# A change to a kernel

A Trainium2 kernel in raw Bass. Each change is traced through the code before it is run; then its result is given, and at the end why.

## The inputs

The reference program's inputs, by name, type and shape:

~~~text
x: float32 [4, 512, 128]
ctx_768: float32 [4, 32, 96]
mask_BxS2_bf1: bool [4, 32]
g_xattn: float32 [2]
g_ffn: float32 [2]
L0_xattn_Wq: float32 [128, 512]
L0_xattn_Wk: float32 [96, 512]
L0_xattn_Wv: float32 [96, 512]
L0_xattn_Wout: float32 [512, 128]
L0_xattn_bout: float32 [128]
L0_ffn_Wg: float32 [128, 8]
L0_ffn_w1: float32 [128, 512]
L0_ffn_w2: float32 [512, 128]
L1_xattn_Wq: float32 [128, 128]
L1_xattn_Wk: float32 [96, 128]
L1_xattn_Wv: float32 [96, 128]
L1_xattn_Wo: float32 [128, 128]
L1_ffn_Wg: float32 [8, 128]
L1_ffn_routing_bias: float32 [8]
L1_ffn_W1: float32 [8, 341, 128]
L1_ffn_W2: float32 [8, 341, 128]
L1_ffn_W3: float32 [8, 128, 341]
L1_ffn_Ws1: float32 [341, 128]
L1_ffn_Ws2: float32 [341, 128]
L1_ffn_Ws3: float32 [128, 341]
~~~

## The kernel

This version passes the check below. Parts that the changes do not touch are left out, as marked.

~~~python
import concourse.bass as bass
from concourse import mybir
from contextlib import ExitStack
ROWS, D = 128, 128
UNITS, TILES = 4, 16
PER_UNIT = TILES // UNITS
UTOK = ROWS * PER_UNIT
KEYS, CTX = 32, 96
HEADS = (8, 16)
HEAD_DIM = (64, 8)
DFF0 = 512
CH0 = DFF0 // ROWS
EXPERTS = 8
HID = D * 2 * 4 // 3
FULL = HID // ROWS
REST = HID - FULL * ROWS
PACK = ROWS // EXPERTS
PACKED = REST // PACK
ENDS = REST - PACKED * PACK
NG = FULL * (1 + EXPERTS) + PACKED + 1
FIRST_GATED = FULL
GATED = NG - FIRST_GATED
CCOLS = 3 * ROWS
PER_LOAD = 3
LOADS = NG // PER_LOAD
# ... lines 26 to 31 left out
LNS = 3 * UNITS
EPS = 1e-5
F32_EPS = 1.1920928955078125e-07
LOWEST_BF16 = -3.3895313892515355e38
def flamingo_kernel(nc, x, ctx_wk0, wv0, wq0t, wo0, wkv1, square_w, small, bout, mask, ff0, ew,
                    gate_scratch, out):
    f32, f32r, bf16 = mybir.dt.float32, mybir.dt.float32r, mybir.dt.bfloat16
    ALU, ACT, AX = mybir.AluOpType, mybir.ActivationFunctionType, mybir.AxisListType
    ctx = ExitStack()
    with ctx:
        def sb(name, shape, dt=f32):
            return ctx.enter_context(nc.sbuf_tensor(name, shape, dt))
        def sem(name):
            return ctx.enter_context(nc.semaphore(name))
        X = sb("X", [ROWS, TILES, D])
# ... lines 47 to 51 left out
        GH = [sb(f"g{i}_hi", [ROWS, UNITS, HEADS[i] * KEYS], f32r) for i in range(2)]
        GL = [sb(f"g{i}_lo", [ROWS, UNITS, HEADS[i] * KEYS], f32r) for i in range(2)]
        VW = [sb(f"vw{i}", [ROWS, UNITS * HEADS[i] // 4, D]) for i in range(2)]
# ... lines 55 to 62 left out
        SC = [arena[:, UTOK * i:UTOK * (i + 1)] for i in range(6)]
        PTS = arena[:, 6 * UTOK:14 * UTOK].rearrange("p (i c n) -> p i c n", i=2, c=4)
# ... lines 65 to 69 left out
        KB = arena[:, 0:UNITS * UTOK].rearrange("p (u n) -> p u n", u=UNITS)
        VB = VW[1][:].rearrange("p (u c) n -> p u (c n)", u=UNITS)
        PT = [PTS[:, t // 4, t % 4].rearrange("p (c n) -> p c n", c=4) for t in range(8)]
        raw = [ew_raw[:, 0], ew_raw[:, 1]] + [arena[:, 6 * UTOK + n * PER_LOAD * CCOLS:6 * UTOK + (n + 1) * PER_LOAD * CCOLS]
                                              for n in range(3)]
        RAW_OF = (0, 1, 0, 2, 3, 4, 1, 0, 2)
# ... lines 76 to 83 left out
        WB_PACKED, WB_LAST = EXPERTS, EXPERTS + 1
# ... lines 85 to 95 left out
        tg = sb("tg", [ROWS, 4])
# ... lines 97 to 102 left out
        mhalf = sb("mhalf", [ROWS, PER_UNIT])
        rs = sb("rs", [ROWS, LNS + 1, PER_UNIT])
        cmat = sb("cmat", [ROWS, ROWS])
        wq1c = sb("wq1c", [ROWS, D])
# ... lines 107 to 109 left out
        ssum = sb("ssum", [ROWS, 6, HEADS[1]])
        srec = sb("srec", [ROWS, 6, HEADS[1]])
        gl = sb("gl", [ROWS, PER_UNIT, EXPERTS])
        gs = sb("gs", [ROWS, PER_UNIT, EXPERTS])
        ge = sb("ge", [ROWS, PER_UNIT, EXPERTS])
        gq = sb("gq", [ROWS, PER_UNIT, EXPERTS])
        gp = sb("gp", [ROWS, PER_UNIT, EXPERTS])
        gt = sb("gt", [ROWS, PER_UNIT, EXPERTS])
        gr = sb("gr", [ROWS, PER_UNIT, EXPERTS])
        gw = sb("gw", [ROWS, PER_UNIT, EXPERTS])
        go = sb("go", [ROWS, PER_UNIT, EXPERTS])
        g4 = sb("g4", [ROWS, 6, PER_UNIT])
        w0 = sb("w0", [ROWS, 2, PER_UNIT])
        BANK = [ctx.enter_context(nc.psum_tensor(f"bank{i}", [ROWS, 512], f32)) for i in range(8)]
        XT, AUX, OT, OB = BANK[0], BANK[1], BANK[6], BANK[7]
        in_k0, in_wq0, in_wo0, in_wv0 = sem("in_k0"), sem("in_wq0"), sem("in_wo0"), sem("in_wv0")
        in_square, in_kv1, in_small = sem("in_square"), sem("in_kv1"), sem("in_small")
        in_x = [sem(f"in_x{u}") for u in range(UNITS)]
        in_ew = [sem(f"in_ew{n}") for n in range(1 + LOADS)]
        raw_rounded, raw_split = sem("raw_rounded"), sem("raw_split")
        consts = sem("consts")
        wq0_c, wq1_c, w_step, cmat_done = sem("wq0_centred"), sem("wq1_centred"), sem("w_step"), sem("cmat_done")
        w1_ps, w1_hi, w1_lo = sem("w1_ps"), sem("w1_hi_done"), sem("w1_lo_done")
        tanh_done, mask_done = sem("tanh_done"), sem("mask_done")
        k0_ps, v0_ps, k0_sb, v0_sb = sem("k0_ps"), sem("v0_ps"), sem("k0_sb"), sem("v0_sb")
        kv1_ps, kv1_done, kvb_done = sem("kv1_ps"), sem("kv1_done"), sem("kvb_done")
        g_ps = [sem(f"g{i}_ps") for i in range(2)]
        g_hi = [sem(f"g{i}_hi_done") for i in range(2)]
        g_lo = [sem(f"g{i}_lo_done") for i in range(2)]
        vw_ps = [sem(f"vw{i}_ps") for i in range(2)]
        vw_sb = [sem(f"vw{i}_sb") for i in range(2)]
# ... lines 141 to 156 left out
        h0_ps, h0_hi, h0_lo = sem("h0_ps"), sem("h0_hi"), sem("h0_lo")
        gate_ps, gate_sb, gate_step = sem("gate_ps"), sem("gate_sb"), sem("gate_step")
        glT_ps, glT_sb, gl_ps, chain = sem("glT_ps"), sem("glT_sb"), sem("gl_ps"), sem("gate_chain")
        top_sub, top_exp = sem("top_sub"), sem("top_exp")
        gate_sub, gate_exped, w1_done = sem("gate_sub"), sem("gate_exp"), sem("w1_done")
        wT_ps, wT_sb, w_out = sem("wT_ps"), sem("wT_sb"), sem("w_out")
        wb_in = [sem(f"wb_in{i}") for i in range(EXPERTS + 2)]
        h_ps, v_ps, silu_done, act_done = sem("h_ps"), sem("v_ps"), sem("silu_done"), sem("act_done")
        act_hi, act_lo = sem("act_hi_done"), sem("act_lo_done")
        act_gated, sum_sb, last_slot = sem("act_gated"), sem("sum_sb"), sem("last_slot_free")
        stored = sem("stored")
        def xt(u):
            return slice(u * UTOK, (u + 1) * UTOK)
        def heads_of(view, n):
            return view.rearrange("p (h j) -> p h j", h=n)
        LAG_EXP, LAG_SUM, LAG_NORM, LAG_PT, LAG_AV, LAG_RES = 1, 1, 2, 3, 4, 5
        STEPS = TILES + LAG_RES
        TAIL_GLT, TAIL_GLT_SB, TAIL_GL, TAIL_EXP, TAIL_WT = 15, 16, 16, 17, 18
        TAIL_GATES = {17: (0, 1, 2), 18: (3, 4, 5, 6, 7)}
        LN_AT, C_AT = 10, 5
        HBANK = BANK[2:5]
        def unit_ends(t):
            return 0 <= t < TILES and t % PER_UNIT == PER_UNIT - 1
        AHEAD, SUM_AT, BACK_AT, RES_AT, EDGE = 3, 2, 1, 4, 5
        UP = BANK[2:6]
        def hbank(j):
            return UP[2 * j % 4]
        def vbank(j):
            return UP[(2 * j + 1) % 4]
        def gates_of(c):
            if c < FULL * (1 + EXPERTS):
                return c // FULL - 1, ROWS
            return (WB_PACKED, ROWS) if c < NG - 1 else (WB_LAST, EXPERTS * ENDS)
        P_STATS, P_AGGR, P_VAR, P_RSTD, P_NORM, P_XT, P_HI, P_LO = 5, 6, 7, 7, 9, 8, 12, 12
        P_GLT, P_GLT_SB, P_GL, P_EXP, P_WT, P_WT_SB = 10, 14, 12, 17, 18, 22
        GATE_STEPS = (15, 16, 16, 17, 17, 18, 19, 20)
        CHAIN = 12
        block = ctx.enter_context(nc.Block())
        @block.sync
        def _(sp):
# ... lines 197 to 215 left out
            def gate_weights(u):
# ... lines 217 to 220 left out
                for n in range(EXPERTS + 2):
# ... lines 222 to 229 left out
                    else:
                        k = PACK if n == WB_PACKED else ENDS
                        sp.dma_start(wb[n][0:EXPERTS * k, :],
                                     gate_scratch[rows, None, :].to_broadcast([EXPERTS, k, UTOK])).then_inc(wb_in[n], 16)
            for u in range(UNITS + 1):
                if u < UNITS:
# ... lines 236 to 241 left out
        def _(pool):
# ... lines 243 to 252 left out
            def inverse_std(q):
                pool.wait_ge(ln_var, q + 1)
                nc.gpsimd.tensor_tensor(rs[:, q, :], ve[:, q % 2, :], mhalf[:], ALU.pow).then_inc(ln_inv, 1)
            def split_low_0(part):
                w = slice(*PLAIN0[part])
                if part == 0:
                    pool.wait_ge(raw_rounded, 1)
                last = nc.gpsimd.tensor_tensor(ff0l[:, w], raw[0][:, w], ff0h[:, w].bitcast(f32), ALU.subtract)
                if part == 3:
                    last.then_inc(raw_split, 1)
            def split_low(n):
                pool.wait_ge(raw_rounded, n + 1)
                c = slice((n - 1) * PER_LOAD, n * PER_LOAD)
                nc.gpsimd.tensor_tensor(ewl[:, c, :],
                                        raw[RAW_OF[n]][:, 0:PER_LOAD * CCOLS].rearrange("p (c n) -> p c n", c=PER_LOAD),
                                        ewh[:, c, :].bitcast(f32), ALU.subtract).then_inc(raw_split, 1)
            def attention(i):
                nh = HEADS[i]
                for s in range(TILES + LAG_NORM):
                    t = s - LAG_NORM
                    if t >= 0:
                        pool.wait_ge(p_rec[i], t + 1)
                        v = heads_of(SC[t % 6][:, 0:nh * KEYS], nh)
                        nc.gpsimd.tensor_tensor(v, v, srec[:, t % 6, 0:nh, None].to_broadcast([ROWS, nh, KEYS]),
                                                ALU.mult).then_inc(p_norm[i], 1)
                    if s < TILES:
                        pool.wait_ge(s_max[i], s + 1)
                        v = heads_of(SC[s % 6][:, 0:nh * KEYS], nh)
                        nc.gpsimd.tensor_tensor(v, v, smax[:, s % 6, 0:nh, None].to_broadcast([ROWS, nh, KEYS]),
                                                ALU.subtract).then_inc(s_sub[i], 1)
                        if s % PER_UNIT == 1 and 2 * i * UNITS + s // PER_UNIT + 2 <= 3 * UNITS:
                            inverse_std(2 * i * UNITS + s // PER_UNIT + 2)
                    if i == 0 and s in (6, 8, 10, 12):
                        split_low_0(s // 2 - 3)
            def spread(dst, n, u):
                nc.gpsimd.tensor_tensor(
                    heads_of(dst[:, u, :], HEADS[1]),
                    kv1[:, n, None, u * KEYS:(u + 1) * KEYS].to_broadcast([D, HEADS[1], KEYS]),
                    hm_sb[:, :, None].to_broadcast([D, HEADS[1], KEYS]), ALU.mult).then_inc(kvb_done, 1)
            pool.wait_ge(in_square, 16)
            nc.gpsimd.tensor_scalar(cmat[:], ident, 1.0 / D, None, ALU.subtract).then_inc(cmat_done, 1)
            inverse_std(0)
            inverse_std(1)
# ... lines 296 to 306 left out
            def experts(u, j0, j1):
                for j in range(j0, j1):
                    c, r = j % NG, j % 3
                    if c >= FIRST_GATED:
# ... lines 311 to 314 left out
                        nc.gpsimd.tensor_tensor(act[0:rows, r, :], act[0:rows, r, :], wb[n][0:rows, :],
                                                ALU.mult).then_inc(act_gated, 1)
                    if j == P_RSTD and not isinstance(u, int):
                        pool.wait_ge(ln_var, u + (3 * UNITS + 2))
                        nc.gpsimd.tensor_tensor(rs[:, LNS, :], ve[:, 0, :], mhalf[:], ALU.pow).then_inc(ln_rstd, 1)
            experts(0, 0, EDGE)
            with pool.Fori(0, UNITS - 1) as u:
# ... lines 322 to 324 left out
        def _(act_e):
            act_e.dma_start(X[:, 0:PER_UNIT, :], x[0]).then_inc(in_x[0], 16)
            act_e.dma_start(wkv1_sb[:], wkv1).then_inc(in_kv1, 16)
            def round_high(n):
                act_e.wait_ge(in_ew[n], 16)
                if n == 0:
                    nc.scalar.activation(ff0h[:, W20:WG0], raw[0][:, W20:WG0], ACT.Copy)
                    nc.scalar.activation(ff0h[:, WG1:], raw[0][:, WG1:FF0COLS], ACT.Copy).then_inc(raw_rounded, 1)
                else:
                    nc.scalar.activation(ewh[:, (n - 1) * PER_LOAD:n * PER_LOAD, :],
                                         raw[RAW_OF[n]][:, 0:PER_LOAD * CCOLS].rearrange("p (c n) -> p c n", c=PER_LOAD),
                                         ACT.Copy).then_inc(raw_rounded, 1)
            def normalise(tiles):
                act_e.wait_ge(ln_rstd, 1)
                for k in tiles:
                    last = nc.scalar.activation(xn[:, 0, k, :], X[:, k, :], ACT.Identity,
                                                scale=rs[:, LNS, k:k + 1], bias=nmr[:, k:k + 1])
                if k == PER_UNIT - 1:
                    last.then_inc(xn_done, 1)
            def centred_high(part):
                act_e.wait_ge(w1_ps, part + 1)
                w = slice(0, DFF0) if part == 0 else slice(WG0, WG0 + EXPERTS)
                nc.scalar.activation(ff0h[:, w], AUX[:, 0:DFF0 if part == 0 else EXPERTS], ACT.Copy).then_inc(w1_hi, 1)
            def transposed_high(q):
                act_e.wait_ge(xt_ps, q + 1)
                nc.scalar.activation(xth[:, xt(q % UNITS)], XT[:], ACT.Copy).then_inc(xt_hi, 1)
            def gate_weights_out(n):
                act_e.wait_ge(wT_ps, n + 1)
                if not isinstance(n, int):
                    act_e.wait_ge(w_out, n * 16)
                nc.scalar.activation(wT, AUX[0:EXPERTS, :], ACT.Copy).then_inc(wT_sb, 1)
            def gate_exp(n):
                act_e.wait_ge(top_sub, n + 1)
                nc.scalar.activation(ge[:], gq[:], ACT.Exp).then_inc(top_exp, 1)
            def gate_logits_out(n):
                act_e.wait_ge(glT_ps, n + 1)
                nc.scalar.activation(glT, AUX[0:EXPERTS, :], ACT.Copy).then_inc(glT_sb, 1)
            def attention(i):
                nh = HEADS[i]
                nch = nh // 4
                for s in range(TILES + LAG_PT):
                    if s < TILES:
                        act_e.wait_ge(s_ps[i], s + 1)
                        if s >= 6:
                            act_e.wait_ge(pt_ps[i], s - 5)
                        nc.scalar.activation(SC[s % 6][:, 0:nh * KEYS], BANK[2 + s % 2][:, 0:nh * KEYS],
                                             ACT.Copy).then_inc(s_sb[i], 1)
                        if s == 2 if i == 0 and s < PER_UNIT else s % PER_UNIT == 1:
                            transposed_high(2 * i * UNITS + s // PER_UNIT + 1)
                    if i == 1 and s < 3:
                        ffn_tail(UNITS - 1, s)
                    t = s - LAG_EXP
                    if 0 <= t < TILES:
                        u, k = divmod(t, PER_UNIT)
                        if k == 0:
                            act_e.wait_ge(ln_inv, 2 * i * UNITS + u + 1)
                        act_e.wait_ge(s_sub[i], t + 1)
                        nc.scalar.activation(SC[t % 6][:, 0:nh * KEYS], SC[t % 6][:, 0:nh * KEYS], ACT.Exp,
                                             scale=rs[:, 2 * i * UNITS + u, k:k + 1]).then_inc(p_exp[i], 1)
                    if i == 1 and s == TILES + LAG_PT - 1:
                        silu_of(0, 0)
                    t = s - LAG_PT
                    if t >= 0:
                        act_e.wait_ge(pt_ps[i], t + 1)
                        if t >= 8:
                            act_e.wait_ge(o_ps[2 * i], t - 7)
                        nc.scalar.activation(PT[t % 8][:, 0:nch, :],
                                             BANK[4 + t % 2][:, 0:nch * ROWS].rearrange("p (c n) -> p c n", c=nch),
                                             ACT.Copy).then_inc(pt_sb[i], 1)
                    if i == 1 and s in (LN_AT, LN_AT + 1):
                        normalise((0, 1) if s == LN_AT else (2, 3))
                    if i == 0:
                        if s in (C_AT + 1, C_AT + 4):
                            centred_high((s - C_AT) // 4)
                        if s in (2, 3):
                            vw0_out(s - 2)
                        if s == 4:
                            act_e.wait_ge(in_small, 48)
                            nc.scalar.activation(tg[:], gains, ACT.Tanh).then_inc(tanh_done, 1)
                        if s in (5, TILES + 1):
                            round_high(s // TILES)
                    if i == 1 and s == TAIL_GLT_SB:
                        gate_logits_out(0)
                    if i == 1 and s == TAIL_EXP:
                        gate_exp(0)
            def silu_of(u, j):
                act_e.wait_ge(h_ps, u * NG + (j + 1))
                nc.scalar.activation(silu[:, j % 3, :], hbank(j)[:], ACT.Silu).then_inc(silu_done, 1)
            def vw0_out(half):
                act_e.wait_ge(vw_ps[0], half + 1)
                nc.scalar.activation(VW[0][:, 4 * half:4 * half + 4, :],
                                     (AUX, BANK[5])[half][:].rearrange("p (c n) -> p c n", c=4),
                                     ACT.Copy).then_inc(vw_sb[0], 1)
            def ffn_tail(u, part):
                if part == 0:
                    act_e.wait_ge(g_ps[1], u + 1)
                    nc.scalar.activation(GH[1][:, u, :], BANK[5][:], ACT.Copy).then_inc(g_hi[1], 1)
                if part == 2:
                    act_e.wait_ge(vw_ps[1], u + 1)
                    nc.scalar.activation(VW[1][:, 4 * u:4 * u + 4, :], BANK[5][:].rearrange("p (c n) -> p c n", c=4),
                                         ACT.Copy).then_inc(vw_sb[1], 1)
                if part == 1:
                    act_e.wait_ge(o_ps[1], u + 1)
                    if u >= 1:
                        act_e.wait_ge(b_ps[1], u)
                    nc.scalar.activation(oT[:], OT[:], ACT.Copy).then_inc(o1_sb, 1)
# ... lines 431 to 437 left out
            for n in range(2):
                nc.scalar.activation(
                    GH[0][:].rearrange("p b (h i j) -> p b h i j", h=4, i=2)[:, :, :, n, :],
                    BANK[6 + n][:].rearrange("p (h b j) -> p b h j", h=4, b=UNITS), ACT.Copy).then_inc(g_hi[0], 1)
            transposed_high(0)
            attention(0)
            for u in range(UNITS):
                for c in range(CH0):
                    g = u * CH0 + c
                    act_e.wait_ge(h0_ps, g + 1)
                    nc.scalar.activation(acth[:, g % 3, :], HBANK[g % 3][:], ACT.Relu).then_inc(h0_hi, 1)
                    if c < 3 and u:
                        ffn_tail(u - 1, c)
                    if c == 2:
                        transposed_high(UNITS + u + 1)
                    if c in (0, 3) and u * 2 + 2 + c // 3 <= LOADS:
                        round_high(u * 2 + 2 + c // 3)
                act_e.wait_ge(gate_sub, u + 1)
                nc.scalar.activation(ge[:], gq[:], ACT.Exp).then_inc(gate_exped, 1)
            attention(1)
            gate_weights_out(0)
            def high(u, j):
                if j % NG < FIRST_GATED:
                    act_e.wait_ge(act_done, u * NG + (j + 1))
                else:
                    act_e.wait_ge(act_gated, u * GATED + (j // NG * GATED + j % NG - FIRST_GATED + 1))
                nc.scalar.activation(acth[:, j % 3, :], act[:, j % 3, :], ACT.Copy).then_inc(act_hi, 1)
            def sum_out(u):
                act_e.wait_ge(o_ps[3], u + 1)
                nc.scalar.activation(acc, OT[:], ACT.Copy).then_inc(sum_sb, 1)
            def experts(u, j0, j1):
                for j in range(j0, j1):
                    if j >= 1:
                        silu_of(u, j)
# ... lines 472 to 494 left out
        def _(dve):
            count = [0]
            def link(ins):
                count[0] += 1
                ins.then_inc(gate_step, 1)
                dve.wait_ge(gate_step, count[0])
            def norm_stats(q):
                s, u = divmod(q, UNITS)
                if s == 0:
                    dve.wait_ge(in_x[u], 16)
                else:
                    dve.wait_ge(x_new[s - 1], u + 1)
                if q >= 2:
                    dve.wait_ge(ln_inv, q - 1)
                for k in range(PER_UNIT):
                    last = nc.vector.bn_stats(stats[:, k, :], X[:, u * PER_UNIT + k, :])
                last.then_inc(ln_step, 1)
            def norm_aggregate(q):
                dve.wait_ge(ln_step, 2 * q + 1)
                for k in range(PER_UNIT):
                    last = nc.vector.bn_aggr(mv[:, q % 2, k, :], stats[:, k, :])
                last.then_inc(ln_step, 1)
            def norm_variance(q):
                dve.wait_ge(ln_step, 2 * q + 2)
                nc.vector.tensor_scalar(ve[:, q % 2, :], mv[:, q % 2, :, 1], EPS, None, ALU.add).then_inc(ln_var, 1)
            def norm_scale():
                dve.wait_ge(ln_inv, LNS + 1)
                nc.vector.scalar_tensor_tensor(nmr[:], mv[:, LNS % 2, :, 0], -1.0, rs[:, LNS, :],
                                               ALU.mult, ALU.mult).then_inc(ln_rstd, 1)
            def centre_wq0():
                dve.wait_ge(in_wq0, 16)
                nc.vector.reduce_sum(wsum0[:], wq0_sb, AX.X).then_inc(w_step, 1)
                dve.wait_ge(w_step, 1)
                nc.vector.scalar_tensor_tensor(wq0_sb, wsum0[:, :, None].to_broadcast([ROWS, 4, D]), -1.0 / D, wq0_sb,
                                               ALU.mult, ALU.add).then_inc(wq0_c, 1)
            def centre_wq1():
                dve.wait_ge(in_square, 16)
                nc.vector.reduce_sum(wsum1[:, 0:1], wq1_sb, AX.X).then_inc(w_step, 1)
                dve.wait_ge(w_step, 2)
                nc.vector.tensor_scalar(wsum1[:, 1:2], wsum1[:, 0:1], 1.0 / D, None, ALU.mult).then_inc(w_step, 1)
                dve.wait_ge(w_step, 3)
                nc.vector.tensor_scalar(wq1c[:], wq1_sb, wsum1[:, 1:2], float(HEAD_DIM[1]) ** -0.5, ALU.subtract,
                                        ALU.mult).then_inc(wq1_c, 1)
            def centred_low(part):
                dve.wait_ge(w1_hi, part + 1)
                w = slice(0, DFF0) if part == 0 else slice(WG0, WG0 + EXPERTS)
                nc.vector.tensor_tensor(ff0l[:, w], AUX[:, 0:DFF0 if part == 0 else EXPERTS], ff0h[:, w].bitcast(f32),
                                        ALU.subtract).then_inc(w1_lo, 1)
            def spread(col, n=EXPERTS):
                return col.to_broadcast([ROWS, PER_UNIT, n])
            def top_two(u, part):
                if part == 0:
                    dve.wait_ge(gate_ps, u + 1)
                    dve.wait_ge(ln_inv, UNITS + u + 1)
                    nc.vector.tensor_tensor(gl[:], AUX[:, 0:PER_UNIT * EXPERTS].rearrange("p (k e) -> p k e", k=PER_UNIT),
                                            spread(rs[:, UNITS + u, :, None]), ALU.mult).then_inc(gate_sb, 1)
                    dve.wait_ge(gate_sb, u + 1)
                    for k in range(PER_UNIT):
                        last = nc.vector.max(gs[:, k, :], gl[:, k, :])
                    link(last)
                    nc.vector.tensor_tensor(gq[:], gs[:], spread(gs[:, :, 0:1]), ALU.subtract).then_inc(gate_sub, 1)
                if part == 1:
                    dve.wait_ge(gate_exped, u + 1)
                    nc.vector.reduce_sum(g4[:, 1, :], ge[:, :, 0:2], AX.X)
                    link(nc.vector.reduce_sum(g4[:, 0, :], ge[:], AX.X))
                    link(nc.vector.reciprocal(g4[:, 2, :], g4[:, 0, :]))
                if part == 2:
                    link(nc.vector.tensor_tensor(g4[:, 3, :], g4[:, 1, :], g4[:, 2, :], ALU.mult))
                    link(nc.vector.tensor_scalar(g4[:, 4, :], g4[:, 3, :], F32_EPS, None, ALU.max))
                if part == 3:
                    link(nc.vector.reciprocal(g4[:, 5, :], g4[:, 4, :]))
                    link(nc.vector.scalar_tensor_tensor(g4[:, 0, :], g4[:, 3, :], tg[:, 2:3], g4[:, 5, :],
                                                        ALU.mult, ALU.mult))
                    link(nc.vector.tensor_tensor(w0[:, u % 2, :], g4[:, 0, :], rs[:, UNITS + u, :], ALU.mult))
            def weighted_residual(u):
                dve.wait_ge(b_ps[1], u + 1)
                for k in range(PER_UNIT):
                    xk = X[:, u * PER_UNIT + k, :]
                    last = nc.vector.scalar_tensor_tensor(xk, OB[:, k * ROWS:(k + 1) * ROWS], w0[:, u % 2, k:k + 1],
                                                          xk, ALU.mult, ALU.add)
                last.then_inc(x_new[1], 1)
            def ffn_tail(u, c):
                if c == 0:
                    dve.wait_ge(g_hi[1], u + 1)
                    nc.vector.tensor_tensor(GL[1][:, u, :], BANK[5][:], GH[1][:, u, :].bitcast(f32),
                                            ALU.subtract).then_inc(g_lo[1], 1)
                top_two(u, 1 + c)
                if c == 2:
                    weighted_residual(u)
            def transposed_low(q):
                dve.wait_ge(xt_hi, q + 1)
                nc.vector.tensor_tensor(xtl[:, xt(q % UNITS)], XT[:], xth[:, xt(q % UNITS)].bitcast(f32),
                                        ALU.subtract).then_inc(xt_lo, 1)
            def attention(i):
                nh = HEADS[i]
                for s in range(STEPS):
                    q = 2 * i * UNITS + s // PER_UNIT + 1
                    norm_here = s < TILES and s % PER_UNIT == 1 and q + 1 <= 3 * UNITS
                    if s < TILES:
                        dve.wait_ge(s_sb[i], s + 1)
                        if i == 1 and s < 6:
                            dve.wait_ge(p_norm[0], TILES)
                        nc.vector.reduce_max(smax[:, s % 6, 0:nh], heads_of(SC[s % 6][:, 0:nh * KEYS], nh),
                                             AX.X).then_inc(s_max[i], 1)
                    if norm_here:
                        norm_aggregate(q + 1)
                    if i == 1 and s == LN_AT:
                        norm_scale()
                    t = s - LAG_SUM
                    if 0 <= t < TILES:
                        dve.wait_ge(p_exp[i], t + 1)
                        nc.vector.reduce_sum(ssum[:, t % 6, 0:nh], heads_of(SC[t % 6][:, 0:nh * KEYS], nh),
                                             AX.X).then_inc(p_sum[i], 1)
                    if norm_here:
                        norm_variance(q + 1)
                    if 0 <= t < TILES:
                        dve.wait_ge(p_sum[i], t + 1)
                        nc.vector.reciprocal(srec[:, t % 6, 0:nh], ssum[:, t % 6, 0:nh]).then_inc(p_rec[i], 1)
                    if s < TILES and s % PER_UNIT == 2:
                        transposed_low(q)
                    if i == 0 and s in (C_AT + 1, C_AT + 4):
                        centred_low((s - C_AT) // 4)
                    if i == 1 and s < 3:
                        ffn_tail(UNITS - 1, s)
                    if i == 1 and s == STEPS - 1:
                        dve.wait_ge(pt_ps[1], TILES)
                        activation(0, 0)
                    t = s - LAG_RES
                    if unit_ends(t):
                        residual(2 * i, t // PER_UNIT)
                    if s < TILES and s % PER_UNIT == 0 and q + 1 <= 3 * UNITS:
                        norm_stats(q + 1)
                    if i == 1:
                        for part in TAIL_GATES.get(s, ()):
                            top_four(0, part)
            def top_four(n, part):
                def linked(ins, at):
                    ins.then_inc(chain, 1)
                    dve.wait_ge(chain, n * CHAIN + at)
# ... lines 634 to 642 left out
                if part == 2:
                    linked(nc.vector.tensor_tensor(gq[:], gl[:], spread(gs[:, :, 0:1]), ALU.subtract), 3)
                    nc.vector.tensor_tensor(gt[:], gl[:], spread(gs[:, :, 3:4]), ALU.is_gt).then_inc(top_sub, 1)
                    dve.wait_ge(top_sub, n + 1)
                if part == 3:
# ... lines 648 to 661 left out
                if part == 7:
                    linked(nc.vector.reciprocal(g4[:, 2, :], g4[:, 1, :]), 12)
                    if not isinstance(n, int):
                        dve.wait_ge(wT_ps, n)
                    nc.vector.tensor_tensor(gw[:], gp[:], spread(g4[:, 2, :, None]), ALU.mult).then_inc(w1_done, 1)
            def residual(s, u):
                xu = X[:, u * PER_UNIT:(u + 1) * PER_UNIT, :]
                dve.wait_ge(o_ps[s], (u + 1) * PER_UNIT)
                dve.wait_ge(tanh_done, 1)
                nc.vector.scalar_tensor_tensor(xu, BANK[6 + u % 2][:].rearrange("p (k d) -> p k d", k=PER_UNIT),
                                               tg[:, s // 2:s // 2 + 1], xu, ALU.mult, ALU.add).then_inc(x_new[s], 1)
            def activation(u, j):
                dve.wait_ge(v_ps, u * NG + (j + 1))
                dve.wait_ge(silu_done, u * NG + (j + 1))
                nc.vector.tensor_tensor(act[:, j % 3, :], silu[:, j % 3, :], vbank(j)[:],
                                        ALU.mult).then_inc(act_done, 1)
            centre_wq0()
            for q in (0, 1):
# ... lines 680 to 683 left out
            for n in range(2):
# ... lines 685 to 687 left out
                nc.vector.tensor_tensor(v, BANK[6 + n][:].rearrange("p (h b j) -> p b h j", h=4, b=UNITS), w,
                                        ALU.subtract).then_inc(g_lo[0], 1)
            transposed_low(0)
            dve.wait_ge(v0_ps, 1)
# ... lines 692 to 694 left out
            dve.wait_ge(consts, 8)
            nc.vector.tensor_scalar(mask_b[0:1, :], mask_i[:], 1.0, -LOWEST_BF16, ALU.subtract,
                                    ALU.mult).then_inc(mask_done, 1)
            norm_stats(UNITS + 2)
            for u in range(UNITS):
                for c in range(CH0):
                    g = u * CH0 + c
                    dve.wait_ge(h0_hi, g + 1)
                    nc.vector.scalar_tensor_tensor(actl[:, g % 3, :], HBANK[g % 3][:], 0.0,
                                                   acth[:, g % 3, :].bitcast(f32), ALU.max,
                                                   ALU.subtract).then_inc(h0_lo, 1)
                    if c == 0:
                        norm_aggregate(UNITS + u + 2)
                    if c < 3 and u:
                        ffn_tail(u - 1, c)
                    if c == 0:
                        norm_variance(UNITS + u + 2)
                    if c == 2:
                        transposed_low(UNITS + u + 1)
                        top_two(u, 0)
                    if c == CH0 - 1 and u < UNITS - 1:
                        norm_stats(UNITS + u + 3)
            attention(1)
            def prepare(n, j):
                if j == P_STATS:
                    dve.wait_ge(x_new[2], UNITS)
                    for k in range(PER_UNIT):
                        last = nc.vector.bn_stats(stats[:, k, :], X[:, bass.ds(n * PER_UNIT + k, 1), :])
                    last.then_inc(ln_step, 1)
                if j == P_AGGR:
                    for k in range(PER_UNIT):
                        last = nc.vector.bn_aggr(mv[:, 0, k, :], stats[:, k, :])
                    last.then_inc(ln_step, 1)
                if j == P_VAR:
                    dve.wait_ge(ln_step, n * 2 + (6 * UNITS + 2))
                    nc.vector.tensor_scalar(ve[:, 0, :], mv[:, 0, :, 1], EPS, None, ALU.add).then_inc(ln_var, 1)
                if j in (P_NORM, P_NORM + 1):
                    dve.wait_ge(ln_rstd, n + 1)
# ... lines 733 to 738 left out
                if j == P_LO:
                    dve.wait_ge(xt_hi, n + (3 * UNITS + 1))
                    xs = bass.ds(n * UTOK, UTOK)
                    nc.vector.tensor_tensor(xtl[:, xs], XT[:], xth[:, xs].bitcast(f32), ALU.subtract).then_inc(xt_lo, 1)
                for part, at in enumerate(GATE_STEPS):
                    if j == at:
                        top_four(n, part)
            def expert_residual(u):
                dve.wait_ge(b_ps[3], u + 1)
                xu = X[:, bass.ds(u * PER_UNIT, PER_UNIT), :]
                nc.vector.scalar_tensor_tensor(xu, OB[:].rearrange("p (k d) -> p k d", k=PER_UNIT), tg[:, 3:4], xu,
                                               ALU.mult, ALU.add).then_inc(x_new[3], 1)
            def experts(u, j0, j1):
                for j in range(j0, j1):
# ... lines 753 to 764 left out
            def low(u, j):
                dve.wait_ge(act_hi, u * NG + (j + 1))
                nc.vector.tensor_tensor(actl[:, j % 3, :], act[:, j % 3, :], acth[:, j % 3, :].bitcast(f32),
                                        ALU.subtract).then_inc(act_lo, 1)
            experts(0, 0, EDGE)
            with dve.Fori(0, UNITS - 1) as u:
# ... lines 771 to 775 left out
        def _(pe):
            def product(out_, hi_lo, moving):
                (h, l), (mh, ml) = hi_lo, moving
                nc.tensor.matmul(out_, h, mh, start=True, stop=False)
                nc.tensor.matmul(out_, h, ml, start=False, stop=False)
                return nc.tensor.matmul(out_, l, mh, start=False, stop=True)
# ... lines 782 to 795 left out
            def transpose_back(u):
                pe.wait_ge(o1_sb, u + 1)
                if u >= 1:
                    pe.wait_ge(x_new[1], u)
                else:
                    pe.wait_ge(x_new[0], UNITS)
                for k in range(PER_UNIT):
                    last = nc.tensor.transpose(OB[:, k * ROWS:(k + 1) * ROWS], oT[:, k * ROWS:(k + 1) * ROWS],
                                               ident)
                last.then_inc(b_ps[1], 1)
            def attention(i, begin_next):
                nh = HEADS[i]
                nch, cols = nh // 4, nh * KEYS
                for s in range(TILES + LAG_AV):
                    if s < TILES:
                        u = s // PER_UNIT
                        if s % PER_UNIT == 0:
                            pe.wait_ge(xt_lo, 2 * i * UNITS + u + 1)
                            if i == 1:
                                pe.wait_ge(g_lo[1], u + 1)
                        if s >= 2:
                            pe.wait_ge(s_sb[i], s - 1)
                        tok = slice(s * ROWS, (s + 1) * ROWS)
                        bank = BANK[2 + s % 2][:, 0:cols]
                        nc.tensor.matmul(bank, xth[:, tok], GH[i][:, u, :], start=True, stop=False)
                        nc.tensor.matmul(bank, xth[:, tok], GL[i][:, u, :], start=False, stop=False)
                        last = nc.tensor.matmul(bank, xtl[:, tok], GH[i][:, u, :], start=False, stop=(i == 0))
                        if i == 1:
                            last = nc.tensor.matmul(
                                bank, first_row[:],
                                mask_b[:, u * KEYS:(u + 1) * KEYS].rearrange("p (h j) -> p h j", h=1).to_broadcast([ROWS, nh, KEYS]),
                                start=False, stop=True)
                        last.then_inc(s_ps[i], 1)
                    t = s - LAG_PT
                    if t in (0, 1):
                        pe.wait_ge(vw_sb[i], t + 1 if i == 0 else UNITS)
                    if 0 <= t < TILES:
                        pe.wait_ge(p_norm[i], t + 1)
                        if t >= 2:
                            pe.wait_ge(pt_sb[i], t - 1)
                        for c in range(nch):
                            last = nc.tensor.transpose(BANK[4 + t % 2][:, c * ROWS:(c + 1) * ROWS],
                                                       SC[t % 6][:, c * ROWS:(c + 1) * ROWS], ident)
                        last.then_inc(pt_ps[i], 1)
                    t = s - LAG_AV
                    if 0 <= t < TILES:
                        u, k = divmod(t, PER_UNIT)
                        pe.wait_ge(pt_sb[i], t + 1)
                        if k == 0 and u >= 2:
                            pe.wait_ge(x_new[2 * i], u - 1)
                        elif t == 0 and i == 1:
                            pe.wait_ge(x_new[1], UNITS)
                        o = BANK[6 + u % 2][:, k * ROWS:(k + 1) * ROWS]
                        for c in range(nch):
                            last = nc.tensor.matmul(o, PT[t % 8][:, c, :], VW[i][:, u * nch + c, :],
                                                    start=(c == 0), stop=(c == nch - 1))
                        last.then_inc(o_ps[2 * i], 1)
                    begin_next(s)
                    if s < TILES and (s == 1 if i == 0 and s < PER_UNIT else s % PER_UNIT == 0):
                        transpose_x(2 * i * UNITS + s // PER_UNIT + 1)
            def make_kv0(w, bank, done):
                for h in range(4):
                    last = nc.tensor.matmul(bank[:, h * ROWS:(h + 1) * ROWS], w[0:CTX, h * ROWS:(h + 1) * ROWS],
                                            ctx_sb, start=True, stop=True)
                last.then_inc(done, 1)
# ... lines 861 to 907 left out
                product(HBANK[g % 3][:], (ff0h[:, w], ff0l[:, w]), (xth[:, xt(u)], xtl[:, xt(u)])).then_inc(h0_ps, 1)
            def down0(g):
                u, c = divmod(g, CH0)
                pe.wait_ge(h0_lo, g + 1)
                if c == 0:
                    if u >= 1:
                        pe.wait_ge(o1_sb, u)
                    else:
                        pe.wait_ge(x_new[0], UNITS)
                w = slice(W20 + c * D, W20 + (c + 1) * D)
                nc.tensor.matmul(OT[:], ff0h[:, w], acth[:, g % 3, :], start=(c == 0), stop=False)
                nc.tensor.matmul(OT[:], ff0h[:, w], actl[:, g % 3, :], start=False, stop=False)
                return nc.tensor.matmul(OT[:], ff0l[:, w], acth[:, g % 3, :], start=False, stop=(c == CH0 - 1))
            def gate_logits(u):
                if u >= 1:
                    pe.wait_ge(gate_sb, u)
                w = slice(WG0, WG0 + EXPERTS)
                for k in range(PER_UNIT):
                    tok = slice(u * UTOK + k * ROWS, u * UTOK + (k + 1) * ROWS)
                    last = product(AUX[:, k * EXPERTS:(k + 1) * EXPERTS], (xth[:, tok], xtl[:, tok]),
                                   (ff0h[:, w], ff0l[:, w]))
                last.then_inc(gate_ps, 1)
            def make_g1(u):
                pe.wait_ge(kvb_done, 2 * u + 1)
                if u >= 1:
                    pe.wait_ge(vw_sb[1], u)
                if u == 0:
                    pe.wait_ge(wq1_c, 1)
                nc.tensor.matmul(BANK[5][:], wq1c[:], KB[:, u, :], start=True, stop=True).then_inc(g_ps[1], 1)
            def make_vw1(u):
                pe.wait_ge(kvb_done, 2 * u + 2)
                pe.wait_ge(g_lo[1], u + 1)
                for c in range(4):
                    last = nc.tensor.matmul(BANK[5][:, c * ROWS:(c + 1) * ROWS], VB[:, u, c * ROWS:(c + 1) * ROWS],
                                            wo1_sb, start=True, stop=True)
                last.then_inc(vw_ps[1], 1)
            def centre_w1(part):
                if part == 0:
                    pe.wait_ge(in_ew[0], 16)
                    pe.wait_ge(cmat_done, 1)
                    pe.wait_ge(vw_sb[0], 1)
                else:
                    pe.wait_ge(w1_lo, 1)
                w = slice(0, DFF0) if part == 0 else slice(WG0, WG0 + EXPERTS)
                nc.tensor.matmul(AUX[:, 0:DFF0 if part == 0 else EXPERTS], cmat[:], raw[0][:, w], start=True,
                                 stop=True).then_inc(w1_ps, 1)
            def begin_ffn(s):
                if s in (1, 2):
                    make_vw0(s - 1)
                if s in (C_AT, C_AT + 3):
                    centre_w1((s - C_AT) // 3)
                if s >= TILES + LAG_AV - 3:
                    up0(s - (TILES + LAG_AV - 3))
# ... lines 961 to 1014 left out
            def experts(u, j0, j1, last_up):
                for j in range(j0, j1):
                    if j + AHEAD <= last_up:
                        up(u, j + AHEAD)
                    if j == NG + BACK_AT:
                        back(u)
                    down(u, j)
                    if not isinstance(u, int):
                        prepare(u + 1, j)
            def back(u):
                pe.wait_ge(sum_sb, u + 1)
                pe.wait_ge(x_new[2], UNITS)
                for k in range(PER_UNIT):
                    last = nc.tensor.transpose(OB[:, k * ROWS:(k + 1) * ROWS], acc[:, k * ROWS:(k + 1) * ROWS], ident)
                last.then_inc(b_ps[3], 1)
            def gate_logits_t(n):
                w = slice(WG1, FF0COLS)
                xs = bass.ds(n * UTOK, UTOK)
                pe.wait_ge(xt_lo, n + (3 * UNITS + 1))
                product(AUX[:], (ff0h[:, w], ff0l[:, w]), (xth[:, xs], xtl[:, xs])).then_inc(glT_ps, 1)
            def gate_logits_back(n):
                for k in range(PER_UNIT):
                    last = nc.tensor.transpose(XT[:, k * EXPERTS:(k + 1) * EXPERTS],
                                               glT[:, k * ROWS:(k + 1) * ROWS], square_sb[0:EXPERTS, 0:EXPERTS])
                last.then_inc(gl_ps, 1)
            def gate_weights_t(n):
                pe.wait_ge(w1_done, n + 1)
                for k in range(PER_UNIT):
                    last = nc.tensor.transpose(AUX[0:EXPERTS, k * ROWS:(k + 1) * ROWS], gw[:, k, :], ident)
                last.then_inc(wT_ps, 1)
            def prepare(n, j):
                if j == P_XT:
                    pe.wait_ge(xn_done, n + 1)
                    for k in range(PER_UNIT):
                        last = nc.tensor.transpose(XT[:, k * ROWS:(k + 1) * ROWS], xn[:, 0, k, :], ident)
                    last.then_inc(xt_ps, 1)
                if j == P_GLT:
                    gate_logits_t(n)
                if j == P_GL:
                    gate_logits_back(n)
                if j == P_WT:
                    gate_weights_t(n)
# ... lines 1057 to 1079 left out
def kernel(**inputs):
# ... lines 1081 to 1084 left out
    def rows(w, n):
        out = np.zeros((n * ROWS, w.shape[1]), w.dtype)
        out[:w.shape[0]] = w
        return out.reshape(n, ROWS, w.shape[1]).transpose(1, 0, 2).reshape(ROWS, -1)
# ... lines 1089 to 1096 left out
    def hidden_rows(shared, routed):
        w = np.concatenate([shared[None], routed])
        w = np.concatenate([w, np.zeros((1 + EXPERTS, 1, D), w.dtype)], axis=1)
        return w[idx[..., 0], idx[..., 1]]
# ... lines 1101 to 1123 left out
    args = {k: nc.dram_tensor(k + "_dram", v.shape, mybir.dt.from_np(v.dtype), kind="ExternalInput").ap()
            for k, v in arrays.items()}
    scratch = nc.dram_tensor("gate_scratch", (UNITS * EXPERTS, UTOK), mybir.dt.float32, kind="Internal").ap()
    out = nc.dram_tensor("out_dram", (UNITS, ROWS, PER_UNIT, D), mybir.dt.float32, kind="ExternalOutput").ap()
# ... lines 1128 to 1132 left out
~~~

## The check

Each version is built for the chip and then run in the instruction-level simulator with its race detector on. The run must end, and the outputs must be finite and agree with the reference within bounds. A version can fail by a data race, a semaphore race, a deadlock, NaN or inf, wrong values, a read of memory that it has not written, or a refusal by the build. The simulator fills memory that was never written with NaN and refuses most reads of bytes that still belong to an earlier tile.

## Change 1, to the kernel above

~~~diff
--- before.py
+++ after.py
@@ -122,6 +122,9 @@
         w0 = sb("w0", [ROWS, 2, PER_UNIT])
         BANK = [ctx.enter_context(nc.psum_tensor(f"bank{i}", [ROWS, 512], f32)) for i in range(8)]
         XT, AUX, OT, OB = BANK[0], BANK[1], BANK[6], BANK[7]
+        fl, fs = (AUX[:, n * PER_UNIT * EXPERTS:(n + 1) * PER_UNIT * EXPERTS].rearrange("p (k e) -> p k e", k=PER_UNIT)
+                  for n in (1, 2))
+        f4 = AUX[:, 3 * PER_UNIT * EXPERTS:3 * PER_UNIT * EXPERTS + 4 * PER_UNIT].rearrange("p (i k) -> p i k", i=4)
         in_k0, in_wq0, in_wo0, in_wv0 = sem("in_k0"), sem("in_wq0"), sem("in_wo0"), sem("in_wv0")
         in_square, in_kv1, in_small = sem("in_square"), sem("in_kv1"), sem("in_small")
         in_x = [sem(f"in_x{u}") for u in range(UNITS)]
@@ -174,6 +177,7 @@
         TAIL_GLT, TAIL_GLT_SB, TAIL_GL, TAIL_EXP, TAIL_WT = 15, 16, 16, 17, 18
         TAIL_GATES = {17: (0, 1, 2), 18: (3, 4, 5, 6, 7)}
         LN_AT, C_AT = 10, 5
+        TOP_STEPS = 9
         HBANK = BANK[2:5]
         def unit_ends(t):
             return 0 <= t < TILES and t % PER_UNIT == PER_UNIT - 1
@@ -450,10 +454,11 @@
                         ffn_tail(u - 1, c)
                     if c == 2:
                         transposed_high(UNITS + u + 1)
+                    if c == 2:
+                        act_e.wait_ge(gate_sub, u + 1)
+                        nc.scalar.activation(ge[:], gq[:], ACT.Exp).then_inc(gate_exped, 1)
                     if c in (0, 3) and u * 2 + 2 + c // 3 <= LOADS:
                         round_high(u * 2 + 2 + c // 3)
-                act_e.wait_ge(gate_sub, u + 1)
-                nc.scalar.activation(ge[:], gq[:], ACT.Exp).then_inc(gate_exped, 1)
             attention(1)
             gate_weights_out(0)
             def high(u, j):
@@ -546,26 +551,27 @@
                 if part == 0:
                     dve.wait_ge(gate_ps, u + 1)
                     dve.wait_ge(ln_inv, UNITS + u + 1)
-                    nc.vector.tensor_tensor(gl[:], AUX[:, 0:PER_UNIT * EXPERTS].rearrange("p (k e) -> p k e", k=PER_UNIT),
+                    nc.vector.tensor_tensor(fl, AUX[:, 0:PER_UNIT * EXPERTS].rearrange("p (k e) -> p k e", k=PER_UNIT),
                                             spread(rs[:, UNITS + u, :, None]), ALU.mult).then_inc(gate_sb, 1)
                     dve.wait_ge(gate_sb, u + 1)
                     for k in range(PER_UNIT):
-                        last = nc.vector.max(gs[:, k, :], gl[:, k, :])
+                        last = nc.vector.max(fs[:, k, :], fl[:, k, :])
                     link(last)
-                    nc.vector.tensor_tensor(gq[:], gs[:], spread(gs[:, :, 0:1]), ALU.subtract).then_inc(gate_sub, 1)
+                    link(nc.vector.tensor_copy(g4[:, 0, :], fs[:, :, 0]))
+                    nc.vector.tensor_tensor(gq[:], fs, spread(g4[:, 0, :, None]), ALU.subtract).then_inc(gate_sub, 1)
                 if part == 1:
                     dve.wait_ge(gate_exped, u + 1)
-                    nc.vector.reduce_sum(g4[:, 1, :], ge[:, :, 0:2], AX.X)
-                    link(nc.vector.reduce_sum(g4[:, 0, :], ge[:], AX.X))
-                    link(nc.vector.reciprocal(g4[:, 2, :], g4[:, 0, :]))
+                    nc.vector.reduce_sum(f4[:, 1, :], ge[:, :, 0:2], AX.X)
+                    link(nc.vector.reduce_sum(f4[:, 0, :], ge[:], AX.X))
+                    link(nc.vector.reciprocal(g4[:, 2, :], f4[:, 0, :]))
                 if part == 2:
-                    link(nc.vector.tensor_tensor(g4[:, 3, :], g4[:, 1, :], g4[:, 2, :], ALU.mult))
-                    link(nc.vector.tensor_scalar(g4[:, 4, :], g4[:, 3, :], F32_EPS, None, ALU.max))
+                    link(nc.vector.tensor_tensor(f4[:, 2, :], f4[:, 1, :], g4[:, 2, :], ALU.mult))
+                    link(nc.vector.tensor_scalar(f4[:, 3, :], f4[:, 2, :], F32_EPS, None, ALU.max))
                 if part == 3:
-                    link(nc.vector.reciprocal(g4[:, 5, :], g4[:, 4, :]))
-                    link(nc.vector.scalar_tensor_tensor(g4[:, 0, :], g4[:, 3, :], tg[:, 2:3], g4[:, 5, :],
+                    link(nc.vector.reciprocal(g4[:, 5, :], f4[:, 3, :]))
+                    link(nc.vector.scalar_tensor_tensor(f4[:, 0, :], f4[:, 2, :], tg[:, 2:3], g4[:, 5, :],
                                                         ALU.mult, ALU.mult))
-                    link(nc.vector.tensor_tensor(w0[:, u % 2, :], g4[:, 0, :], rs[:, UNITS + u, :], ALU.mult))
+                    link(nc.vector.tensor_tensor(w0[:, u % 2, :], f4[:, 0, :], rs[:, UNITS + u, :], ALU.mult))
             def weighted_residual(u):
                 dve.wait_ge(b_ps[1], u + 1)
                 for k in range(PER_UNIT):
@@ -578,7 +584,6 @@
                     dve.wait_ge(g_hi[1], u + 1)
                     nc.vector.tensor_tensor(GL[1][:, u, :], BANK[5][:], GH[1][:, u, :].bitcast(f32),
                                             ALU.subtract).then_inc(g_lo[1], 1)
-                top_two(u, 1 + c)
                 if c == 2:
                     weighted_residual(u)
             def transposed_low(q):
@@ -709,9 +714,14 @@
                         ffn_tail(u - 1, c)
                     if c == 0:
                         norm_variance(UNITS + u + 2)
+                    if c == 1:
+                        top_two(u, 0)
                     if c == 2:
                         transposed_low(UNITS + u + 1)
-                        top_two(u, 0)
+                        top_two(u, 1)
+                    if c == 3:
+                        top_two(u, 2)
+                        top_two(u, 3)
                     if c == CH0 - 1 and u < UNITS - 1:
                         norm_stats(UNITS + u + 3)
             attention(1)
@@ -920,7 +930,7 @@
                 return nc.tensor.matmul(OT[:], ff0l[:, w], acth[:, g % 3, :], start=False, stop=(c == CH0 - 1))
             def gate_logits(u):
                 if u >= 1:
-                    pe.wait_ge(gate_sb, u)
+                    pe.wait_ge(gate_step, u * TOP_STEPS)
                 w = slice(WG0, WG0 + EXPERTS)
                 for k in range(PER_UNIT):
                     tok = slice(u * UTOK + k * ROWS, u * UTOK + (k + 1) * ROWS)
~~~

### Trace

1. The diff, hunk by hunk.
- New views in AUX (BANK[1]): `fl` and `fs`, [128,4,8] each, and `f4`, [128,4,4].
- `TOP_STEPS = 9`.
- ACT: the Exp of `gq` into `ge` moves from after the chunk loop to c == 2.
- DVE `top_two`: the logits, maxima and four statistics move from `gl`, `gs`, `g4` to `fl`, `fs`, `f4`; one linked copy into `g4[:, 0, :]` is added.
- DVE `ffn_tail` loses `top_two(u, 1 + c)`.
- The DVE loop calls part 0 at c == 1, part 1 at c == 2, parts 2 and 3 at c == 3.
- PE `gate_logits` waits `gate_step >= u * TOP_STEPS` instead of `gate_sb >= u`.

2. Extents. PER_UNIT * EXPERTS = 32. Matmuls write AUX columns 0:32, `fl` is 32:64, `fs` 64:96, and `f4` 96:112 as four rows of four. All lie inside the 512 fp32 columns of one bank, and none overlap. The elements are fp32, so the Trainium skill's PSUM page on 4-byte engine writes is met.

3. Do any DVE instructions take two tensor inputs from PSUM? The Trainium skill's PSUM page says the second would be read as zeros.
- `fl` = AUX times `rs`: one.
- `max` reads `fl` only; the copy reads `fs` only.
- `gq` = `fs` minus `g4[:, 0]`: one, because the maximum was copied to SBUF.
- Both `reduce_sum` calls read `ge` in SBUF.
- `reciprocal(g4[:, 2, :], f4[:, 0, :])`: one.
- `f4[:, 2]` = `f4[:, 1]` times `g4[:, 2]`: one. The `tensor_scalar` reads `f4[:, 2]`: one.
- `g4[:, 5]` from `f4[:, 3]`: one. The `scalar_tensor_tensor` takes `f4[:, 2]` from PSUM, `tg` and `g4[:, 5]` from SBUF. `w0` takes `f4[:, 0]` and `rs`.
No instruction has two.

4. Is each new location written before it is read? `fl` is followed by `dve.wait_ge(gate_sb, u + 1)`. The four `max` calls end in `link(last)`, the copy in its own link. `f4[:, 1]` is unlinked, but the following `reduce_sum` on the same FIFO engine is linked, and `f4[:, 1]` is first read after that link and the reciprocal's. `f4[:, 2]`, `f4[:, 3]`, `g4[:, 5]` and `f4[:, 0]` are each linked before use. The old row `f4[:, 0]` (sum of exponentials) is replaced only after its reciprocal was linked. The arithmetic is the former one, row for row.

5. The count. Part 0 links twice (max, copy), part 1 twice, part 2 twice, part 3 three times: 2 + 2 + 2 + 3 = 9. `count[0]` reaches 9, 18, 27, 36 after units 0 to 3. `gate_logits(1)` waits 9, `gate_logits(2)` 18, `gate_logits(3)` 27. The ninth link of each unit is the `w0` product, the last reader of AUX. So the constant is exact.

6. Can PE and DVE meet in bank 1, as the skill's PSUM page warns? For unit 0, DVE enters after `gate_ps >= 1`, and PE's next write there waits `gate_step >= 9`. For unit 2, DVE enters at `gate_ps >= 3` and PE returns at 27. After unit 3 the next printed writer is `gate_logits_t(0)`, which waits `xt_lo >= 13`. DVE adds that increment inside `attention(1)`, after its own wait for `gate_step` 36. The earlier users, `make_vw0` and `centre_w1`, precede the FFN; `centred_low` reads AUX before any `top_two`. ACT reads AUX in this phase in no printed line: its Exp reads `gq` and writes `ge`, both SBUF. HBANK is banks 2 to 4, the tails use BANK[5], OT and OB, and transposes use XT. The start flag of `gate_logits` clears written-bits, not data, and comes after the scratch is dead.

7. Reuse of `gq` and `ge`. Unit 1's `gq` write follows unit 0's part 1, which waited `gate_exped >= 1`, so ACT has read it. ACT's Exp for unit 1 waits `gate_sub >= 2`, issued after unit 0's linked readers of `ge`. This closes both directions.

8. Does removing `top_two` from `ffn_tail` leave `w0` late? `w0[:, u % 2]` is now made at c == 3 of unit u, and `weighted_residual(u)` reads it at c == 2 of unit u + 1. Unit 0: slot 0 made in unit 0, read in unit 1. Unit 2 rewrites slot 0 at its c == 3, after that read. Unit 3: slot 1 made in the loop, read at s == 2 of `attention(1)`. The `w0` link orders write before read. `tg` was waited for by the earlier `residual` calls through `tanh_done`, and `rs[UNITS + u]` by part 0's `ln_inv` wait.

9. ACT against DVE. ACT at c == 2 does the Relu of chunk 2, `ffn_tail(u - 1, 2)`, `transposed_high`, then waits `gate_sub >= u + 1`. DVE supplies that at c == 1, needing only chunk 1's Relu and PE's `gate_ps`. DVE's part 1 at c == 2 waits `gate_exped`, after it has issued chunk 2's low part and `transposed_low`. ACT's preceding wait on `vw_ps[1]` needs `g_lo[1]`, issued at c == 0; its `xt_ps` wait was already required before DVE's `transposed_low`. At c == 3 no new cross-engine wait stands. No cycle between these two.

10. PE against DVE. DVE now waits `gate_ps >= u + 1` at c == 1, before chunk 2's `h0_lo`. Would PE issue `gate_logits(u)` only behind `down0` of chunk 2? The call site is in omitted lines, so this stays unresolved. In the other direction, `gate_logits(u)` waits for DVE's c == 3 of unit u - 1, needing chunk 3's Relu of that unit. If the call sits in unit u's turns, the `up0` calls of unit u - 1 are already issued, and the printed waits form no cycle.

11. `norm_stats(8)` at u = 1, c == 3 waits `x_new[1] >= 1`, given by `weighted_residual(0)` at c == 2 of the same unit. `ln_inv >= UNITS + u + 1` needs a variance already issued: for u = 0 that is q = 4, inverted in `attention(0)`; for u = 2, q = 6, from unit 0. The Pool lines for the middle are omitted.

12. Weighing. The printed lines close operands, extents, counts and ordering. The riskiest new access is the scratch in AUX while PE owns the same bank, closed by `pe.wait_ge(gate_step, u * TOP_STEPS)` with nine links per unit. What remains is the unseen position of `gate_logits` against the earlier wait at c == 1, where only a deadlock could arise. The forecast is a pass.

Verdict before the run: it passes the check (chance of passing: 82 in 100).

### Result

The version passed the check. It also gave the right result on a Trainium2 chip.

## Why change 1 passed

A near version failed with a data race:

~~~text
PsumBankConflict: PSUM bank conflict (core 0): PE WRITE(bank1) and the earlier DVE WRITE(bank1) both use PSUM bank 1, partitions 0-31, and nothing orders them: the earlier instruction is DVE instruction #155 and engine PE is only synchronized with DVE instructions through #153.
Prior Instruction I-1515 : DVE TensorReduce out=[dt.float32@bank1_set+96:[[512, 128], [1, 4]]] in=[dt.float32@ge_set:[[32, 128], [8, 4], [1, 8]]] op=AluOpType.add axis=AxisListType.X  update:S[gate_step]++1
[cut]
~~~

From that version to this one:

~~~diff
--- before.py
+++ after.py
@@ -178,4 +178,5 @@
         TAIL_GATES = {17: (0, 1, 2), 18: (3, 4, 5, 6, 7)}
         LN_AT, C_AT = 10, 5
+        TOP_STEPS = 9
         HBANK = BANK[2:5]
         def unit_ends(t):
@@ -454,8 +455,9 @@
                     if c == 2:
                         transposed_high(UNITS + u + 1)
+                    if c == 2:
+                        act_e.wait_ge(gate_sub, u + 1)
+                        nc.scalar.activation(ge[:], gq[:], ACT.Exp).then_inc(gate_exped, 1)
                     if c in (0, 3) and u * 2 + 2 + c // 3 <= LOADS:
                         round_high(u * 2 + 2 + c // 3)
-                act_e.wait_ge(gate_sub, u + 1)
-                nc.scalar.activation(ge[:], gq[:], ACT.Exp).then_inc(gate_exped, 1)
             attention(1)
             gate_weights_out(0)
@@ -583,5 +585,4 @@
                     nc.vector.tensor_tensor(GL[1][:, u, :], BANK[5][:], GH[1][:, u, :].bitcast(f32),
                                             ALU.subtract).then_inc(g_lo[1], 1)
-                top_two(u, 1 + c)
                 if c == 2:
                     weighted_residual(u)
@@ -714,7 +715,12 @@
                     if c == 0:
                         norm_variance(UNITS + u + 2)
+                    if c == 1:
+                        top_two(u, 0)
                     if c == 2:
                         transposed_low(UNITS + u + 1)
-                        top_two(u, 0)
+                        top_two(u, 1)
+                    if c == 3:
+                        top_two(u, 2)
+                        top_two(u, 3)
                     if c == CH0 - 1 and u < UNITS - 1:
                         norm_stats(UNITS + u + 3)
@@ -925,5 +931,5 @@
             def gate_logits(u):
                 if u >= 1:
-                    pe.wait_ge(gate_sb, u)
+                    pe.wait_ge(gate_step, u * TOP_STEPS)
                 w = slice(WG0, WG0 + EXPERTS)
                 for k in range(PER_UNIT):
~~~

AUX is bank 1. PE's `gate_logits` writes its columns 0:32, and DVE now keeps `fl`, `fs` and `f4` at columns 32:112 of the same bank. Different columns do not help: the PSUM page says two engines must be kept apart by bank and quadrant, and the message applies that rule.

The place easiest to break is PE's return to the bank. `pe.wait_ge(gate_step, u * TOP_STEPS)` holds it. Each unit adds 2 + 2 + 2 + 3 = 9 links, and the ninth sits on the `w0` product, the last DVE access to that unit's scratch. The calls at c == 1, 2 and 3 finish all four parts inside unit u, so 9, 18 and 27 are the right thresholds.

In the near version PE waited `gate_sb >= u`, which only the logits product raises. Parts 1 to 3 ran a unit later, from `ffn_tail`. The message names a DVE TensorReduce writing bank 1 at offset 96 and updating `gate_step`: that is `f4[:, 0, :]` in part 1, instruction #155. PE knew DVE only through #153, likely the `GL[1]` subtract just before part 1's two reductions. The PE write is likely the next unit's `gate_logits`.

The trace in hindsight. The forecast was right. Steps 5 and 6 decided it: nine links per unit, the last on the `w0` product, and PE's waits at 9, 18 and 27; both recount correctly. Step 6 also closes the later writer, since the thirteenth `xt_lo` increment follows the thirty-sixth link.

Step 9 is false in "needing only chunk 1's Relu and PE's `gate_ps`": part 0 also waits `ln_inv >= UNITS + u + 1`, from Pool. Step 11 takes up that wait for two of the units, and for u = 2 it shows only that the variance was issued.

Steps 10 and 11 leaned on left-out lines: the call site of `gate_logits` and Pool's middle. The pass, with the right result on the chip, settles both doubts, including the possible deadlock at c == 1.

To carry over. When engine scratch moves into a PSUM bank that PE also writes, check that PE's wait covers the last scratch access of the round, not just the read of the matmul result, and count the increments per round against the threshold.
